# A change to a kernel

A Trainium2 kernel in Tile for eight cores. Each change is traced through the code before it is run; then its result is given, and at the end why.

## The inputs

From the reference program:

~~~python
kernel_name = 'mk_adj_resnorm_d4_adj_r2_037baf'
~~~

The reference program's inputs, by name, type and shape, before any split over the cores:

~~~text
x: bfloat16 [4096, 128]
adj: bfloat16 [4096, 4096]
L0_gnn_d_list: bfloat16 [3, 4096]
L0_gnn_weight: bfloat16 [128, 128]
L0_gnn_filt: bfloat16 [3, 4096]
L0_gnn_bias: bfloat16 [128]
L1_gnn_t: bfloat16 [1]
L1_gnn_alpha: bfloat16 [1]
L1_gnn_W: bfloat16 [128, 128]
L1_gnn_b: bfloat16 [128]
L2_gnn_W1: bfloat16 [128, 128]
L2_gnn_b1: bfloat16 [128]
L2_gnn_W2: bfloat16 [128, 128]
L2_gnn_b2: bfloat16 [128]
L3_gnn_W: bfloat16 [128, 256]
L3_gnn_b: bfloat16 [128]
~~~

## The kernel

This version passes the check below.

~~~python
import concourse.bass as bass
from concourse import mybir
BF = mybir.dt.bfloat16
F32 = mybir.dt.float32
U32 = mybir.dt.uint32
U16 = mybir.dt.uint16
ALU = mybir.AluOpType
AF = mybir.ActivationFunctionType
AX = mybir.AxisListType
C8 = ("core_a", "core_b", "hbm")
G8 = [list(range(8))]
NB = 4
R = 8
def input_shard_spec():
    return {
        "adj": (C8, None),
        "L0_gnn_d_list": (None, C8),
        "L0_gnn_filt": (None, C8),
    }
def kernel(tc, ins, outs):
    nc = tc.nc
    out = outs[0]
    V, S, T, P = nc.vector, nc.scalar, nc.tensor, nc.gpsimd
    with (
        tc.sbuf_pool(name="const", bufs=1) as cp,
        tc.sbuf_pool(name="work", bufs=4) as wp,
        tc.psum_pool(name="ps", bufs=4) as pp,
        tc.psum_pool(name="acc", bufs=2) as ap,
        tc.manual_schedule(),
    ):
        S.preload_act_table_set("natural_log_exp_and_others")
        def ps(shape, dt=F32):
            return pp.tile(shape, dt, name="ps", tag="ps")
        def accA(shape, dt=F32):
            return ap.tile(shape, dt, name="accA", tag="accA")
        def accB(shape, dt=F32):
            return ap.tile(shape, dt, name="accB", tag="accB")
        def acc4():
            return [accA([128, 128]), accA([128, 128]), accB([128, 128]), accB([128, 128])]
        def const(name, shape, dt=BF):
            return cp.tile(shape, dt, name=name)
        A = const("A", [128, R, NB, 512])
        adj = ins["adj"][:, :].rearrange("(p b) c -> p b c", b=NB)
        X0 = const("X0", [128, R, NB, 128])
        xsrc = ins["x"][:, :].rearrange("(r p b) f -> p r b f", r=R, b=NB)
        def load_a(r):
            nc.sync.dma_start(out=A[:, r], in_=adj[:, :, r * 512:(r + 1) * 512])
        def load_x(c):
            nc.sync.dma_start(out=X0[:, 2 * c:2 * c + 2], in_=xsrc[:, 2 * c:2 * c + 2])
        def load(name, shape, src):
            t = const(name, shape)
            nc.sync.dma_start(out=t[:], in_=src)
            return t
        for c in range(3):
            load_a(2 * c)
            load_x(c)
            load_a(2 * c + 1)
        load_a(6)
        load_x(3)
        W0 = load("W0", [128, 128], ins["L0_gnn_weight"][:, :])
        dl = load("dl", [128, 3, NB], ins["L0_gnn_d_list"][:, :].rearrange("k (p b) -> p k b", b=NB))
        fl = load("fl", [128, 3, NB], ins["L0_gnn_filt"][:, :].rearrange("k (p b) -> p k b", b=NB))
        alc = load("alc", [128, 1], ins["L1_gnn_alpha"][:].partition_broadcast(128))
        load_a(7)
        W1 = load("W1", [128, 128], ins["L1_gnn_W"][:, :])
        W3 = load("W3", [128, 256], ins["L3_gnn_W"][:, :])
        B0 = load("B0", [128, 128], ins["L0_gnn_bias"][:].partition_broadcast(128))
        W2a = load("W2a", [128, 128], ins["L2_gnn_W1"][:, :])
        W2b = load("W2b", [128, 128], ins["L2_gnn_W2"][:, :])
        b1r = load("b1r", [1, 128], ins["L2_gnn_b1"][:].rearrange("(o p) -> o p", o=1))
        B1 = load("B1", [128, 128], ins["L1_gnn_b"][:].partition_broadcast(128))
        B2 = load("B2", [128, 128], ins["L2_gnn_b2"][:].partition_broadcast(128))
        B3 = load("B3", [128, 128], ins["L3_gnn_b"][:].partition_broadcast(128))
        pid = nc.sync.partition_id()
        xloc = load("xloc", [128, NB, 128], ins["x"][bass.ds(pid * 512, 512), :].rearrange("(p b) f -> p b f", b=NB))
        warm = const("warm", [128, 512])
        V.memset(warm[:], 0.0)
        identf = const("identf", [128, 128], F32)
        P.memset(identf[:], 0.0)
        P.affine_select(out=identf[:], in_=identf[:], compare_op=ALU.not_equal, fill=1.0, base=0,
                        pattern=[[-1, 128]], channel_multiplier=1)
        ident = const("ident", [128, 128])
        V.tensor_copy(ident[:], identf[:])
        ones_f = const("ones_f", [128, 1], F32)
        V.memset(ones_f[:], 1.0)
        onesr = const("onesr", [1, 128])
        V.memset(onesr[:], 1.0)
        avg = const("avg", [128, 128])
        V.memset(avg[:], 2.0 ** -7)
        eps = const("eps", [128, 1], F32)
        V.memset(eps[:], 1e-5)
        for _ in range(8):
            wps = ps([128, 512])
            T.matmul(wps[:], warm[:, 0:128], warm[:], start=True, stop=True)
        XV, X1, X2, X3, ZG = ([const(f"{n}{b}", [128, R, 128]) for b in range(NB)] for n in ("XV", "X1", "X2", "X3", "ZG"))
        XR = [const(f"XR{b}", [128, R, 129]) for b in range(NB)]
        RA = const("RA", [128, 2, R, 128])
        XF = [const(f"XF{h}", [128, R, 2, 128]) for h in range(2)]
        stat = [const(f"stat{b}", [128, 128]) for b in range(NB)]
        P.memset(RA[:], -0.5)
        hp = const("hp", [128, NB, 4, 32])
        P.memset(hp[:], 0.0)
        P.memset(hp[:, :, :, 4:7], -0.5)
        masks = const("masks", [128, 3, 4], U32)
        for i, m in enumerate((0xFFF, 0x3F8, 0xC07)):
            P.memset(masks[:, i], m)
        iop = const("iop", [128, 1], F32)
        P.iota(iop[:], pattern=[[0, 1]], base=0, channel_multiplier=8, allow_small_or_imprecise_dtypes=True)
        ioh = const("ioh", [128, 4, 8], F32)
        P.iota(ioh[:], pattern=[[1024, 4], [1, 8]], base=0, channel_multiplier=0, allow_small_or_imprecise_dtypes=True)
        every = XV + X1 + X2 + X3 + ZG + XR + XF + [RA]
        AT = const("AT", [128, 32, 512])
        with tc.collective(replica_groups=G8, shared_outs=[t[:] for t in every], sems=7 * NB + 2 * NB) as cc:
            pool_sems = list(cc.sems)
            def send(dst, src, pat="R p f -> S p R f"):
                s = pool_sems.pop()
                cc.remote_dma_broadcast_einops(dst, src, remote_sem=s, repeat=pat)
                cc.wait_inc(s, 16, acquire=[dst])
            def wave(phases, step, extra=()):
                todo = []
                for p in phases:
                    for b in range(NB):
                        todo.append((p[1] + b * (p[2] if len(p) > 2 else step), len(todo), p[0], (b,)))
                for f, t in extra:
                    todo.append((t, len(todo), f, ()))
                for _, _, f, a in sorted(todo, key=lambda x: x[:2]):
                    f(*a)
            def keep_warm(n):
                wps = ps([128, 512])
                for _ in range(n):
                    T.matmul(wps[:], warm[:, 0:128], warm[:], start=True, stop=True)
            rsp = const("rsp", [128, NB, 4], F32)
            acc0 = accA([128, 512])
            def mm0(r):
                for jb in range(NB):
                    T.matmul(acc0[:], X0[:, r, jb], AT[:, r * 4 + jb, :],
                             start=(r == 0 and jb == 0), stop=(r == 7 and jb == 3))
            sc3 = const("sc3", [128, 3, NB], F32)
            scl = const("scl", [128, NB], F32)
            al = const("al", [128, 1], F32)
            oma = const("oma", [128, 1], F32)
            for r in range(R):
                for hb in range(2):
                    tp = ps([128, 2, 4, 128], BF)
                    for q in range(2):
                        for b in range(NB):
                            T.transpose(tp[:, q, b], A[:, r, b, bass.ds(2 * hb + q, 128, step=4)], ident[:])
                    dst = AT[:, r * 4 + 2 * hb:r * 4 + 2 * hb + 2, :]
                    src = tp[:].rearrange("p q b c -> p q (b c)")
                    V.tensor_copy(dst, src)
                if r > 0:
                    mm0(r - 1)
                if r % 2:
                    c = r // 2
                    for b in (1, 2, 3):
                        junk = wp.tile([128, 2, 512], BF, name="junk")
                        S.activation(junk[:], A[:, 2 * c:2 * c + 2, b], AF.Copy, accum_out=rsp[:, b, c:c + 1])
                    junk = wp.tile([128, 2, 512], BF, name="junk")
                    V.tensor_scalar(junk[:], A[:, 2 * c:2 * c + 2, 0], 1.0, 0.0, op0=ALU.mult, op1=ALU.add,
                                    accum_out=rsp[:, 0, c:c + 1])
            mm0(7)
            V.tensor_mul(sc3[:], dl[:], dl[:])
            V.tensor_mul(sc3[:], sc3[:], fl[:])
            V.tensor_add(scl[:], sc3[:, 0], sc3[:, 1])
            V.tensor_add(scl[:], scl[:], sc3[:, 2])
            v = const("v", [128, NB, 128])
            uT0 = const("uT0", [128, NB, 128])
            v_ps = {}
            def w0(b):
                S.copy(uT0[:, b], acc0[:, b * 128:(b + 1) * 128])
                v_ps[b] = ps([128, 128])
                T.matmul(v_ps[b][:], uT0[:, b], W0[:], start=True, stop=True)
            def w0v(b):
                V.tensor_scalar_mul(v[:, b], v_ps[b][:], scl[:, b:b + 1])
                send(XV[b][:], v[:, b])
            wave([(w0, 0), (w0v, 0.3)], 0.2)
            keep_warm(5)
            rs = const("rs", [128, NB], F32)
            V.reduce_sum(rs[:], rsp[:], axis=AX.X)
            V.tensor_copy(al[:], alc[:])
            V.tensor_scalar(oma[:], al[:], -1.0, 1.0, op0=ALU.mult, op1=ALU.add)
            lnr = const("lnr", [128, NB], F32)
            S.activation(lnr[:], rs[:], AF.Ln)
            dcol = const("dcol", [128, 3, NB], F32)
            dd = dcol[:, 0]
            S.activation(dd, lnr[:], AF.Exp, scale=-0.5)
            hln = const("hln", [128, NB], F32)
            nhln = const("nhln", [128, NB], F32)
            V.tensor_scalar_mul(hln[:], lnr[:], 0.5)
            V.tensor_scalar_mul(nhln[:], lnr[:], -0.5)
            deg = const("deg", [128, NB], F32)
            V.tensor_scalar(deg[:], rs[:], al[:, 0:1], oma[:, 0:1], op0=ALU.mult, op1=ALU.add)
            dz = const("dz", [128, NB], F32)
            V.tensor_single_scalar(dz[:], deg[:], 0.0, op=ALU.is_equal)
            ndz = const("ndz", [128, NB], F32)
            V.tensor_scalar(ndz[:], dz[:], -1.0, 1.0, op0=ALU.mult, op1=ALU.add)
            V.tensor_add(deg[:], deg[:], dz[:])
            ideg = const("ideg", [128, NB], F32)
            V.reciprocal(ideg[:], deg[:])
            V.tensor_mul(ideg[:], ideg[:], ndz[:])
            V.tensor_scalar_mul(dcol[:, 1], ideg[:], al[:, 0:1])
            V.tensor_scalar_mul(dcol[:, 2], ideg[:], oma[:, 0:1])
            WT1 = const("WT1", [128, 128])
            W3T = const("W3T", [128, 2, 128])
            dB = const("dB", [128, 3, 512], F32)
            def prep_w():
                pt = ps([128, 128], BF)
                T.transpose(pt[:], W1[:], ident[:])
                S.copy(WT1[:], pt[:])
                pt = ps([128, 2, 128], BF)
                for h in range(2):
                    T.transpose(pt[:, h], W3[:, h * 128:(h + 1) * 128], ident[:])
                S.copy(W3T[:], pt[:])
            def prep_rows(i):
                pdb = ps([128, 512])
                for b in range(NB):
                    T.matmul(pdb[:, b * 128:(b + 1) * 128], dcol[:, i, b:b + 1].broadcast_to([128, 128]), identf[:],
                             start=True, stop=True)
                S.copy(dB[:, i], pdb[:])
            E = []
            for k in range(2):
                for h in range(2):
                    e = A[:, 4 * k + 2 * h:4 * k + 2 * h + 2].rearrange("p r b c -> p (r b c)").bitcast(F32)
                    P.iota(e.bitcast(U32), pattern=[[1024, 2], [1, 8], [8, 128]], base=h * 2048, channel_multiplier=0)
                    E.append(e)
            class Norm:
                def stats(self, t):
                    self.t = t
                    self.st = wp.tile([128, 6], F32, name="st")
                    V.bn_stats(self.st[:], t)
                def rstd(self, bias=None):
                    self.mv = wp.tile([128, 2], F32, name="mv")
                    V.bn_aggr(self.mv[:], self.st[:])
                    rl = wp.tile([128, 1], F32, name="rl")
                    S.activation(rl[:], self.mv[:, 1:2], AF.Ln, bias=eps[:, 0:1])
                    if bias is not None:
                        self.rx = wp.tile([128, 1], F32, name="rx")
                        S.activation(self.rx[:], rl[:], AF.Exp, scale=-0.5, bias=bias)
                    self.rr = wp.tile([128, 1], F32, name="rr")
                    S.activation(self.rr[:], rl[:], AF.Exp, scale=-0.5)
                def apply(self, out_, scale=None, eng=V):
                    scale = self.rr if scale is None else scale
                    eng.tensor_scalar(out_, self.t, self.mv[:, 0:1], scale[:, 0:1], op0=ALU.subtract, op1=ALU.mult)
            def mm_t(acc_, Xc, jb):
                for r in range(R):
                    for b in range(NB):
                        T.matmul(acc_[b][:], Xc[jb][:, r], AT[:, r * 4 + jb, b * 128:(b + 1) * 128],
                                 start=(jb == 0 and r == 0), stop=False)
            def mm_t_last(acc_, Xc, b):
                for r in range(R):
                    T.matmul(acc_[b][:], Xc[3][:, r], AT[:, r * 4 + 3, b * 128:(b + 1) * 128],
                             start=False, stop=(r == R - 1))
            x1 = const("x1", [128, NB, 128])
            x1s = const("x1s", [128, NB, 128])
            nrm = {}
            prep_w()
            acc1 = acc4()
            for b in range(NB):
                T.matmul(acc1[b][:], ident[:], xloc[:, b], start=True, stop=False)
                T.matmul(acc1[b][:], avg[:], B0[:], start=False, stop=False)
            for jb in range(NB - 1):
                for r in range(R):
                    for b in range(NB):
                        T.matmul(acc1[b][:], AT[:, r * 4 + jb, b * 128:(b + 1) * 128], XV[jb][:, r],
                                 start=False, stop=False)
                if jb == 0:
                    prep_rows(2)
                    prep_rows(1)
                    prep_rows(0)
            def s1_mm(b):
                for r in range(R):
                    T.matmul(acc1[b][:], AT[:, r * 4 + 3, b * 128:(b + 1) * 128], XV[3][:, r],
                             start=False, stop=(r == R - 1))
            def s1_stats(b):
                nrm[b] = Norm()
                nrm[b].stats(acc1[b][:])
            def s1_rstd(b):
                nrm[b].rstd()
            def s1_out(b):
                nrm[b].apply(x1[:, b])
                send(X1[b][:], x1[:, b])
            wave([(s1_mm, 0, 0.5), (s1_stats, 0.75), (s1_rstd, 1.1), (s1_out, 1.85)], 0.6)
            keep_warm(5)
            x2 = const("x2", [128, NB, 128])
            xd = const("xd", [128, NB, 128])
            acc2 = acc4()
            mm_t(acc2, X1, 0)
            for b in range(NB):
                pt = ps([128, 128], BF)
                T.transpose(pt[:], x1[:, b], ident[:])
                V.tensor_mul(x1s[:, b], pt[:], dB[:, 2, b * 128:(b + 1) * 128])
            mm_t(acc2, X1, 1)
            mm_t(acc2, X1, 2)
            uTs, pss, ts_ = {}, {}, {}
            def s2_u(b):
                uTs[b] = wp.tile([128, 128], BF, name="uT")
                V.tensor_mul(uTs[b][:], acc2[b][:], dB[:, 1, b * 128:(b + 1) * 128])
                pss[b] = ps([128, 128])
                T.matmul(pss[b][:], avg[:], B1[:], start=True, stop=False)
                T.matmul(pss[b][:], x1s[:, b], WT1[:], start=False, stop=False)
            def s2_w(b):
                T.matmul(pss[b][:], uTs[b][:], WT1[:], start=False, stop=True)
            def s2_t(b):
                ts_[b] = wp.tile([128, 128], F32, name="t")
                V.scalar_tensor_tensor(ts_[b][:], pss[b][:], 0.0, x1[:, b], op0=ALU.max, op1=ALU.add)
            def t_stats(b):
                nrm[b] = Norm()
                nrm[b].stats(ts_[b][:])
            def s2_rstd(b):
                nrm[b].rstd(bias=nhln[:, b:b + 1])
            def s2_out(b):
                nrm[b].apply(xd[:, b], nrm[b].rx)
                send(X2[b][:], xd[:, b])
            wave([(lambda b: mm_t_last(acc2, X1, b), 0, 0.5), (s2_u, 0.7), (s2_w, 1.0), (s2_t, 1.4), (t_stats, 1.75), (s2_rstd, 2.1),
                  (s2_out, 2.85)], 0.93)
            keep_warm(5)
            for b in range(NB):
                nrm[b].apply(x2[:, b], eng=P)
            xd_d = nc.dram_tensor("xd_d", [4096, 128], BF)
            xd_v = xd_d[:, :].rearrange("(b p r) f -> b p r f", b=NB, r=R)
            for b in range(NB):
                nc.sync.dma_start(out=xd_v[b], in_=X2[b][:])
            acc3 = acc4()
            for jb in range(NB - 1):
                mm_t(acc3, X2, jb)
            zT = const("zT", [128, NB, 128])
            x2b = const("x2b", [128, NB, 128], F32)
            for b in range(NB):
                P.tensor_add(x2b[:, b], x2[:, b], B2[:])
            def s3_u(b):
                uTs[b] = wp.tile([128, 128], BF, name="uT")
                V.tensor_mul(uTs[b][:], acc3[b][:], dB[:, 0, b * 128:(b + 1) * 128])
            zbs = {}
            def s3_w(b):
                pss[b] = ps([128, 256])
                T.matmul(pss[b][:, 0:128], b1r[:], onesr[:], start=True, stop=False)
                T.matmul(pss[b][:, 0:128], W2a[:], uTs[b][:], start=False, stop=True)
            def s3_zb(b):
                zbs[b] = wp.tile([128, 128], F32, name="zb")
                S.copy(zbs[b][:], pss[b][:, 0:128])
            def s3_z(b):
                V.scalar_tensor_tensor(zT[:, b], pss[b][:, 0:128], 0.1, zbs[b][:], op0=ALU.mult, op1=ALU.max)
                send(ZG[b][:], zT[:, b])
            def s3_sq(b):
                zbs[b] = wp.tile([128, 128], F32, name="zsq")
                S.activation(zbs[b][:], zT[:, b], AF.Square)
            def s3_psq(b):
                T.matmul(pss[b][:, 128:129], zbs[b][:], ones_f[:], start=True, stop=True)
            r1s = {}
            def s3_h1(b):
                q = pss[b][:, 128:129].broadcast_to([128, 4])
                V.tensor_copy(hp[:, b, :, 0], q)
                V.tensor_scalar(hp[:, b, :, 3], q, 2.0 ** -22, 1e-10, op0=ALU.mult, op1=ALU.add)
            def s3_h2(b):
                r1s[b] = wp.tile([128, 4], F32, name="r1")
                V.tensor_sub(r1s[b][:], pss[b][:, 128:129].broadcast_to([128, 4]), hp[:, b, :, 0])
            def s3_h3(b):
                V.tensor_copy(hp[:, b, :, 1], r1s[b][:])
            def s3_h4(b):
                V.tensor_sub(hp[:, b, :, 2], r1s[b][:], hp[:, b, :, 1])
            def s3_tr(b):
                T.transpose(pss[b][:, 192:256].bitcast(BF), hp[:, b].rearrange("p g j -> p (g j)"), ident[:])
            def s3_ra(b):
                S.copy(stat[b][:], pss[b][:, 192:256].bitcast(BF))
                for rh in range(2):
                    g = 2 * (b % 2) + rh
                    send(RA[32 * g + 4:32 * g + 7, b // 2], stat[b][0:3])
            order = [(0, 0), (1, 0), (0, 1), (1, 1), (2, 0), (2, 1), (3, 0), (3, 1)]
            gs = {}
            def dist_z(s):
                b, h = order[s]
                gs[s] = g = [accB([128, 512]) if (2 * s + c // 2) % 3 == 2 else ps([128, 512]) for c in range(4)]
                if s > 1:
                    T.matmul(g[0][:], warm[:, 0:128], warm[:], start=True, stop=True)
                for c in range(4):
                    jb, rh = 2 * h + c // 2, c % 2
                    T.matmul(g[c][:], zT[:, b], ZG[jb][:, 4 * rh:4 * rh + 4].rearrange("p r f -> p (r f)"),
                             start=True, stop=False)
            def dist_n(s):
                b, h = order[s]
                e = E[(b % 2) * 2 + h]
                eh = e.bitcast(BF).rearrange("p (c two) -> p c two", two=2)
                g = gs[s]
                for c in range(4):
                    k, rh = 32 * c, c % 2
                    T.matmul(g[c][:], stat[b][k:k + 32],
                             RA[k:k + 32, h, 4 * rh:4 * rh + 4].rearrange("p r f -> p (r f)"),
                             start=False, stop=True, tile_position=(k, 0))
                for c in range(4):
                    S.copy(eh[:, c * 512:(c + 1) * 512, 1], g[c][:])
            def dist(s):
                dist_z(s)
                dist_n(s)
            def warm_a():
                wps = accA([128, 512])
                T.matmul(wps[:], warm[:, 0:128], warm[:], start=True, stop=True)
            wave([(lambda b: mm_t_last(acc3, X2, b), 0, 0.5), (s3_u, 0.7), (s3_w, 1.0), (s3_zb, 1.3), (s3_z, 1.55), (s3_sq, 1.85),
                  (s3_psq, 2.1), (s3_h1, 2.4), (s3_h2, 2.65), (s3_h3, 2.85), (s3_h4, 3.05), (s3_tr, 3.25), (s3_ra, 3.5)], 0.6,
                 extra=[(warm_a, 2.75), (warm_a, 3.1), (warm_a, 3.4), (warm_a, 3.75), (warm_a, 4.0), (warm_a, 4.5)])
            bits = const("bits", [128, NB, 3, 4], U32)
            Sk = const("Sk", [128, NB, 4], F32)
            d2 = const("d2", [128, NB], F32)
            xl = const("xl", [128, NB, 129])
            lob = const("lob", [128, NB, 4])
            hif = const("hif", [128, NB, 4], F32)
            oht = const("oht", [128, NB, 4, 128])
            cand = const("cand", [128, NB, 24], F32)
            top = const("top", [128, NB, 8], F32)
            gat = {}
            lps, ws = {}, {}
            rr24 = const("rr24", [128, 3, 8])
            acc5 = [accA([128, 2, 128]) for _ in range(2)]
            def biggest(s):
                b, h = order[s]
                e = E[(b % 2) * 2 + h]
                for half in range(2 if s in (0, 7) else 1):
                    w = 1024 if s in (0, 7) else 2048
                    n = ncand[b]
                    V.max(cand[:, b, n:n + 8], e[:, half * w:(half + 1) * w])
                    ncand[b] += 8
            ncand = [0] * NB
            def merge(b):
                last = b == NB - 1
                V.max(top[:, b], cand[:, b, 0:ncand[b]])
                ws[b] = wp.tile([128, 4], F32, name="w")
                V.tensor_scalar(ws[b][:], top[:, b, 0:4], -2.0, 1e-10, op0=ALU.mult, op1=ALU.max)
                V.tensor_tensor(bits[:, b], top[:, b, 0:4].bitcast(U32).unsqueeze(1).broadcast_to([128, 3, 4]), masks[:],
                                op=ALU.bitwise_and)
                if last:
                    V.tensor_copy(lob[:, b], bits[:, b, 1])
                else:
                    S.copy(lob[:, b], bits[:, b, 1])
                S.copy(hif[:, b], bits[:, b, 2])
            def chain(b):
                last = b == NB - 1
                w = ws[b]
                S.activation(w[:], w[:], AF.Ln)
                S.activation(w[:], w[:], AF.Exp, scale=0.5)
                ss = wp.tile([128, 1], F32, name="ss")
                S.activation(Sk[:, b], w[:], AF.Exp, scale=-0.5, accum_out=ss[:])
                S.activation(ss[:], ss[:], AF.Ln, bias=rs[:, b:b + 1])
                S.activation(d2[:, b:b + 1], ss[:], AF.Exp, scale=-0.5)
                S.activation(xl[:, b, 128:129], ss[:], AF.Exp, scale=-0.5, bias=hln[:, b:b + 1])
                if last:
                    V.tensor_scalar_mul(xl[:, b, 0:128], x2[:, b], d2[:, b:b + 1])
                else:
                    S.activation(xl[:, b, 0:128], x2[:, b], AF.Copy, scale=d2[:, b:b + 1])
                for k in range(4):
                    if k == (1 if b > 1 else 3):
                        send(XR[b][:], xl[:, b])
                    gat[b, k] = const(f"gt{b}{k}", [128, 128])
                    P.indirect_dma_start(gat[b, k][:], None, xd_d[:, :],
                                         bass.IndirectOffsetOnAxis(ap=bits[:, b, 0, k:k + 1], axis=0))
            def spread(b):
                lps[b] = ps([128, 512])
                for k in range(4):
                    T.matmul(lps[b][:, k * 128:(k + 1) * 128], lob[:, b, k:k + 1].broadcast_to([128, 128]), ident[:],
                             start=True, stop=True)
                if b < NB - 1:
                    lbs = wp.tile([128, 512], BF, name="lbs")
                    S.copy(lbs[:], lps[b][:])
                    lps[b] = lbs
            def onehot(b):
                V.tensor_scalar(oht[:, b].rearrange("p k i -> p (k i)"), lps[b][:], iop[:, 0:1], None, op0=ALU.is_equal)
            def mm5(jb):
                for r in range(R):
                    for h in range(2):
                        T.matmul(acc5[h][:].rearrange("p q i -> p (q i)"), XR[jb][:, r, 0:128],
                                 AT[:, r * 4 + jb, h * 256:(h + 1) * 256], start=(jb == 0 and r == 0), stop=False)
            for s in range(3):
                dist(s)
            biggest(0)
            dist(3)
            biggest(1)
            dist(4)
            biggest(2)
            merge(0)
            chain(0)
            dist(5)
            biggest(3)
            dist(6)
            merge(1)
            spread(0)
            chain(1)
            biggest(4)
            dist(7)
            spread(1)
            mm5(0)
            biggest(5)
            merge(2)
            chain(2)
            mm5(1)
            biggest(6)
            spread(2)
            mm5(2)
            S.copy(rr24[:, 0], XR[0][:, :, 128])
            S.copy(rr24[:, 1], XR[1][:, :, 128])
            S.copy(rr24[:, 2], XR[2][:, :, 128])
            biggest(7)
            merge(3)
            for b in range(3):
                onehot(b)
            spread(3)
            keep_warm(2)
            onehot(3)
            chain(3)
            M = const("M", [128, 16, 32], F32)
            V.tensor_tensor(M[:], ioh[:].rearrange("p b r -> p (b r)").unsqueeze(1).broadcast_to([128, 16, 32]),
                            hif[:].rearrange("p b k -> p (b k)").unsqueeze(2).broadcast_to([128, 16, 32]), op=ALU.is_equal)
            ohp = accB([128, 16, 24])
            prod = const("prod", [128, 16, 24], F32)
            wlate = const("wlate", [128, 16, 9], F32)
            wgt = const("wgt", [128, 16], F32)
            for n in range(16):
                T.matmul(ohp[:, n], oht[:, n // 4, n % 4], rr24[:].rearrange("p b r -> p (b r)"), start=True, stop=True)
            keep_warm(4)
            V.tensor_mul(prod[:], ohp[:], M[:, :, 0:24])
            V.reduce_sum(wlate[:, :, 8], prod[:], axis=AX.X)
            ohl = accB([128, 16, 8])
            for n in range(16):
                T.matmul(ohl[:, n], oht[:, n // 4, n % 4], XR[3][:, :, 128], start=True, stop=True)
            V.tensor_mul(wlate[:, :, 0:8], ohl[:], M[:, :, 24:32])
            V.reduce_sum(wgt[:], wlate[:], axis=AX.X)
            V.tensor_mul(wgt[:], wgt[:], Sk[:].rearrange("p b k -> p (b k)"))
            x3 = const("x3", [128, NB, 128])
            x3T = const("x3T", [128, NB, 128])
            for h in range(2):
                for r in range(R):
                    T.matmul(acc5[h][:].rearrange("p q i -> p (q i)"), XR[3][:, r, 0:128],
                             AT[:, r * 4 + 3, h * 256:(h + 1) * 256], start=False, stop=False)
            def s5_near(b):
                h, q = b // 2, b % 2
                for k in range(4):
                    dg = wp.tile([128, 128], BF, name="dg", tag=f"dg{k}")
                    if k == 3:
                        S.activation(dg[:], ident[:], AF.Copy, scale=wgt[:, 4 * b + k:4 * b + k + 1])
                    else:
                        V.tensor_scalar_mul(dg[:], ident[:], wgt[:, 4 * b + k:4 * b + k + 1])
                    T.matmul(acc5[h][:, q], gat[b, k][:], dg[:], start=False, stop=(q == 1 and k == 3))
            def s5_u(b):
                uTs[b] = wp.tile([128, 128], BF, name="uT")
                S.copy(uTs[b][:], acc5[b // 2][:, b % 2])
            def s5_w(b):
                pss[b] = ps([128, 128])
                T.matmul(pss[b][:], uTs[b][:], W2b[:], start=True, stop=True)
            def s5_t(b):
                ts_[b] = wp.tile([128, 128], F32, name="t")
                V.scalar_tensor_tensor(ts_[b][:], pss[b][:], d2[:, b:b + 1], x2b[:, b], op0=ALU.mult, op1=ALU.add)
            def s5_out(b):
                nrm[b].apply(x3[:, b])
                send(X3[b][:], x3[:, b])
            for b in range(NB):
                s5_near(b)
            wave([(s5_u, 0, 0.2), (s5_w, 0.3, 0.2), (s5_t, 0.7), (t_stats, 1.1), (s1_rstd, 1.45), (s5_out, 2.2)], 0.8)
            keep_warm(5)
            x4 = const("x4", [128, NB, 128])
            outv = out[:, :].rearrange("(r p h q) f -> h p r q f", r=R, h=2, q=2)
            acc6 = acc4()
            mm_t(acc6, X3, 0)
            for b in range(NB):
                pt = ps([128, 128], BF)
                T.transpose(pt[:], x3[:, b], ident[:])
                S.copy(x3T[:, b], pt[:])
            mm_t(acc6, X3, 1)
            mm_t(acc6, X3, 2)
            def s6_u(b):
                uTs[b] = wp.tile([128, 128], BF, name="uT")
                S.copy(uTs[b][:], acc6[b][:])
                pss[b] = ps([128, 128])
                T.matmul(pss[b][:], avg[:], B3[:], start=True, stop=False)
                T.matmul(pss[b][:], x3T[:, b], W3T[:, 0], start=False, stop=False)
            def s6_w(b):
                T.matmul(pss[b][:], uTs[b][:], W3T[:, 1], start=False, stop=True)
            def s6_t(b):
                ts_[b] = wp.tile([128, 128], F32, name="t")
                V.scalar_tensor_tensor(ts_[b][:], pss[b][:], 0.0, x3[:, b], op0=ALU.max, op1=ALU.add)
            def s6_out(b):
                h, q = b // 2, b % 2
                nrm[b].apply(x4[:, b])
                send(XF[h][:, :, q], x4[:, b])
                if b == 1:
                    nc.sync.dma_start(out=outv[0], in_=XF[0][:])
                elif b == 3:
                    nc.sync.dma_start(out=outv[1], in_=XF[1][:])
            wave([(lambda b: mm_t_last(acc6, X3, b), 0, 0.5), (s6_u, 0.7), (s6_w, 1.0), (s6_t, 1.4), (t_stats, 1.75), (s1_rstd, 2.1),
                  (s6_out, 2.85)], 0.75)
~~~

## The check

Each version is built for the chip and then run in the instruction-level simulator with its race detector on. The run must end, and the outputs must be finite and agree with the reference within bounds. A version can fail by a data race, a semaphore race, a deadlock, NaN or inf, wrong values, a read of memory that it has not written, or a refusal by the build. The simulator fills memory that was never written with NaN and refuses most reads of bytes that still belong to an earlier tile. Tile gives a tile its slot at its first write; tiles of one tag take their slots in the order in which the code first writes them, while other ready work may be reordered; a deadlock over slots is found when the kernel is built. The race detector takes semaphore waits and drains, with what follows from them, as order. Queue order serves between TensorE's matmuls and transposes, except in the row-tile case below; on another engine it does not order a compute instruction's write after an earlier compute instruction's read, whatever the distance. It also counts as data races, when nothing orders them, two engines on one PSUM bank and 32-partition quadrant, reads included; two matmuls from different row tiles of one tiling mode into one bank and quadrant; and two Pool instructions in which different Q7 cores both read or both write the same 16 partitions, the cores being counted from each operand's start partition. A wait on an engine's compute instruction covers its earlier compute instructions. Most reads of SBUF or PSUM bytes last written under another tensor's name are refused, padding included.

## Change 1, to the kernel above

~~~diff
--- before.py
+++ after.py
@@ -67,7 +67,7 @@
         B0 = load("B0", [128, 128], ins["L0_gnn_bias"][:].partition_broadcast(128))
         W2a = load("W2a", [128, 128], ins["L2_gnn_W1"][:, :])
         W2b = load("W2b", [128, 128], ins["L2_gnn_W2"][:, :])
-        b1r = load("b1r", [1, 128], ins["L2_gnn_b1"][:].rearrange("(o p) -> o p", o=1))
+        b1r = load("b1r", [128, 128], ins["L2_gnn_b1"][:].partition_broadcast(128))
         B1 = load("B1", [128, 128], ins["L1_gnn_b"][:].partition_broadcast(128))
         B2 = load("B2", [128, 128], ins["L2_gnn_b2"][:].partition_broadcast(128))
         B3 = load("B3", [128, 128], ins["L3_gnn_b"][:].partition_broadcast(128))
@@ -83,8 +83,6 @@
         V.tensor_copy(ident[:], identf[:])
         ones_f = const("ones_f", [128, 1], F32)
         V.memset(ones_f[:], 1.0)
-        onesr = const("onesr", [1, 128])
-        V.memset(onesr[:], 1.0)
         avg = const("avg", [128, 128])
         V.memset(avg[:], 2.0 ** -7)
         eps = const("eps", [128, 1], F32)
@@ -184,9 +182,9 @@
             dcol = const("dcol", [128, 3, NB], F32)
             dd = dcol[:, 0]
             S.activation(dd, lnr[:], AF.Exp, scale=-0.5)
-            hln = const("hln", [128, NB], F32)
+            sqr = const("sqr", [128, NB], F32)
+            S.activation(sqr[:], lnr[:], AF.Exp, scale=0.5)
             nhln = const("nhln", [128, NB], F32)
-            V.tensor_scalar_mul(hln[:], lnr[:], 0.5)
             V.tensor_scalar_mul(nhln[:], lnr[:], -0.5)
             deg = const("deg", [128, NB], F32)
             V.tensor_scalar(deg[:], rs[:], al[:, 0:1], oma[:, 0:1], op0=ALU.mult, op1=ALU.add)
@@ -279,7 +277,7 @@
             def s1_out(b):
                 nrm[b].apply(x1[:, b])
                 send(X1[b][:], x1[:, b])
-            wave([(s1_mm, 0, 0.5), (s1_stats, 0.75), (s1_rstd, 1.1), (s1_out, 1.85)], 0.6)
+            wave([(s1_mm, 0, 0.5), (s1_stats, 0.75), (s1_rstd, 1.4), (s1_out, 2.05)], 0.6)
             keep_warm(5)
             x2 = const("x2", [128, NB, 128])
             xd = const("xd", [128, NB, 128])
@@ -311,8 +309,8 @@
             def s2_out(b):
                 nrm[b].apply(xd[:, b], nrm[b].rx)
                 send(X2[b][:], xd[:, b])
-            wave([(lambda b: mm_t_last(acc2, X1, b), 0, 0.5), (s2_u, 0.7), (s2_w, 1.0), (s2_t, 1.4), (t_stats, 1.75), (s2_rstd, 2.1),
-                  (s2_out, 2.85)], 0.93)
+            wave([(lambda b: mm_t_last(acc2, X1, b), 0, 0.5), (s2_u, 0.7, 0.6), (s2_w, 1.0, 0.6), (s2_t, 1.4), (t_stats, 2.1), (s2_rstd, 2.96),
+                  (s2_out, 4.1)], 0.93)
             keep_warm(5)
             for b in range(NB):
                 nrm[b].apply(x2[:, b], eng=P)
@@ -330,10 +328,10 @@
             def s3_u(b):
                 uTs[b] = wp.tile([128, 128], BF, name="uT")
                 V.tensor_mul(uTs[b][:], acc3[b][:], dB[:, 0, b * 128:(b + 1) * 128])
+                pss[b] = ps([128, 256])
+                T.matmul(pss[b][:, 0:128], b1r[:], avg[:], start=True, stop=False)
             zbs = {}
             def s3_w(b):
-                pss[b] = ps([128, 256])
-                T.matmul(pss[b][:, 0:128], b1r[:], onesr[:], start=True, stop=False)
                 T.matmul(pss[b][:, 0:128], W2a[:], uTs[b][:], start=False, stop=True)
             def s3_zb(b):
                 zbs[b] = wp.tile([128, 128], F32, name="zb")
@@ -370,7 +368,7 @@
             def dist_z(s):
                 b, h = order[s]
                 gs[s] = g = [accB([128, 512]) if (2 * s + c // 2) % 3 == 2 else ps([128, 512]) for c in range(4)]
-                if s > 1:
+                for _ in range(0 if s < 2 else 2):
                     T.matmul(g[0][:], warm[:, 0:128], warm[:], start=True, stop=True)
                 for c in range(4):
                     jb, rh = 2 * h + c // 2, c % 2
@@ -394,9 +392,10 @@
             def warm_a():
                 wps = accA([128, 512])
                 T.matmul(wps[:], warm[:, 0:128], warm[:], start=True, stop=True)
-            wave([(lambda b: mm_t_last(acc3, X2, b), 0, 0.5), (s3_u, 0.7), (s3_w, 1.0), (s3_zb, 1.3), (s3_z, 1.55), (s3_sq, 1.85),
-                  (s3_psq, 2.1), (s3_h1, 2.4), (s3_h2, 2.65), (s3_h3, 2.85), (s3_h4, 3.05), (s3_tr, 3.25), (s3_ra, 3.5)], 0.6,
-                 extra=[(warm_a, 2.75), (warm_a, 3.1), (warm_a, 3.4), (warm_a, 3.75), (warm_a, 4.0), (warm_a, 4.5)])
+            wave([(lambda b: mm_t_last(acc3, X2, b), 0, 0.5), (s3_u, 0.7, 0.5), (s3_w, 1.0, 0.5), (s3_zb, 1.35, 0.5),
+                  (s3_z, 1.65, 0.5), (s3_sq, 2.05), (s3_psq, 2.75), (s3_h1, 3.05), (s3_h2, 3.25), (s3_h3, 3.45), (s3_h4, 3.65),
+                  (s3_tr, 3.9), (s3_ra, 4.2)], 0.55,
+                 extra=[(warm_a, 2.6), (warm_a, 2.9), (warm_a, 3.5), (warm_a, 4.0), (lambda: dist_z(0), 4.7)])
             bits = const("bits", [128, NB, 3, 4], U32)
             Sk = const("Sk", [128, NB, 4], F32)
             d2 = const("d2", [128, NB], F32)
@@ -419,38 +418,38 @@
                     V.max(cand[:, b, n:n + 8], e[:, half * w:(half + 1) * w])
                     ncand[b] += 8
             ncand = [0] * NB
-            def merge(b):
-                last = b == NB - 1
-                V.max(top[:, b], cand[:, b, 0:ncand[b]])
-                ws[b] = wp.tile([128, 4], F32, name="w")
-                V.tensor_scalar(ws[b][:], top[:, b, 0:4], -2.0, 1e-10, op0=ALU.mult, op1=ALU.max)
-                V.tensor_tensor(bits[:, b], top[:, b, 0:4].bitcast(U32).unsqueeze(1).broadcast_to([128, 3, 4]), masks[:],
-                                op=ALU.bitwise_and)
-                if last:
-                    V.tensor_copy(lob[:, b], bits[:, b, 1])
-                else:
-                    S.copy(lob[:, b], bits[:, b, 1])
-                S.copy(hif[:, b], bits[:, b, 2])
-            def chain(b):
-                last = b == NB - 1
-                w = ws[b]
-                S.activation(w[:], w[:], AF.Ln)
-                S.activation(w[:], w[:], AF.Exp, scale=0.5)
-                ss = wp.tile([128, 1], F32, name="ss")
-                S.activation(Sk[:, b], w[:], AF.Exp, scale=-0.5, accum_out=ss[:])
-                S.activation(ss[:], ss[:], AF.Ln, bias=rs[:, b:b + 1])
-                S.activation(d2[:, b:b + 1], ss[:], AF.Exp, scale=-0.5)
-                S.activation(xl[:, b, 128:129], ss[:], AF.Exp, scale=-0.5, bias=hln[:, b:b + 1])
-                if last:
+            def merge(b0, n):
+                for b in range(b0, b0 + n):
+                    V.max(top[:, b], cand[:, b, 0:ncand[b]])
+                bl = slice(b0, b0 + n)
+                V.tensor_scalar(w4[:, bl], top[:, bl, 0:4], -2.0, 1e-10, op0=ALU.mult, op1=ALU.max)
+                V.tensor_tensor(bits[:, bl], top[:, bl, 0:4].bitcast(U32).unsqueeze(2).broadcast_to([128, n, 3, 4]),
+                                masks[:].unsqueeze(1).broadcast_to([128, n, 3, 4]), op=ALU.bitwise_and)
+                if b0 == 3:
+                    V.tensor_copy(lob[:, bl], bits[:, bl, 1])
+            def chain(b0, n):
+                bl = slice(b0, b0 + n)
+                S.activation(w4[:, bl], w4[:, bl], AF.Ln)
+                S.activation(w4[:, bl], w4[:, bl], AF.Exp, scale=0.5)
+                for b in range(b0, b0 + n):
+                    S.activation(Sk[:, b], w4[:, b], AF.Exp, scale=-0.5, accum_out=ss[:, b:b + 1])
+                for b in range(b0, b0 + n):
+                    S.activation(ss[:, b:b + 1], ss[:, b:b + 1], AF.Ln, bias=rs[:, b:b + 1])
+                S.activation(d2[:, bl], ss[:, bl], AF.Exp, scale=-0.5)
+                if b0 < 3:
+                    S.copy(lob[:, bl], bits[:, bl, 1])
+                S.copy(hif[:, bl], bits[:, bl, 2])
+            def scaled(b0, n):
+                for b in range(b0, b0 + n):
                     V.tensor_scalar_mul(xl[:, b, 0:128], x2[:, b], d2[:, b:b + 1])
-                else:
-                    S.activation(xl[:, b, 0:128], x2[:, b], AF.Copy, scale=d2[:, b:b + 1])
-                for k in range(4):
-                    if k == (1 if b > 1 else 3):
-                        send(XR[b][:], xl[:, b])
+                    V.tensor_mul(xl[:, b, 128:129], d2[:, b:b + 1], sqr[:, b:b + 1])
+            def fetch(b, ks):
+                for k in ks:
                     gat[b, k] = const(f"gt{b}{k}", [128, 128])
                     P.indirect_dma_start(gat[b, k][:], None, xd_d[:, :],
                                          bass.IndirectOffsetOnAxis(ap=bits[:, b, 0, k:k + 1], axis=0))
+            w4 = const("w4", [128, NB, 4], F32)
+            ss = const("ss", [128, NB], F32)
             def spread(b):
                 lps[b] = ps([128, 512])
                 for k in range(4):
@@ -462,48 +461,60 @@
                     lps[b] = lbs
             def onehot(b):
                 V.tensor_scalar(oht[:, b].rearrange("p k i -> p (k i)"), lps[b][:], iop[:, 0:1], None, op0=ALU.is_equal)
-            def mm5(jb):
-                for r in range(R):
+            def mm5(jb, rs_=range(R)):
+                for r in rs_:
                     for h in range(2):
                         T.matmul(acc5[h][:].rearrange("p q i -> p (q i)"), XR[jb][:, r, 0:128],
                                  AT[:, r * 4 + jb, h * 256:(h + 1) * 256], start=(jb == 0 and r == 0), stop=False)
-            for s in range(3):
-                dist(s)
+            dist_n(0)
+            dist(1)
+            dist(2)
             biggest(0)
             dist(3)
             biggest(1)
             dist(4)
             biggest(2)
-            merge(0)
-            chain(0)
             dist(5)
             biggest(3)
+            merge(0, 2)
+            chain(0, 2)
+            fetch(0, (0, 1))
             dist(6)
-            merge(1)
-            spread(0)
-            chain(1)
             biggest(4)
+            scaled(0, 2)
+            send(XR[0][:], xl[:, 0])
+            send(XR[1][:], xl[:, 1])
+            fetch(0, (2, 3))
+            fetch(1, (0, 1, 2, 3))
             dist(7)
-            spread(1)
+            biggest(5)
+            merge(2, 1)
+            chain(2, 1)
+            fetch(2, (0,))
             mm5(0)
-            biggest(5)
-            merge(2)
-            chain(2)
+            biggest(6)
+            scaled(2, 1)
+            send(XR[2][:], xl[:, 2])
+            fetch(2, (1, 2, 3))
             mm5(1)
-            biggest(6)
-            spread(2)
-            mm5(2)
+            for b in range(3):
+                spread(b)
             S.copy(rr24[:, 0], XR[0][:, :, 128])
             S.copy(rr24[:, 1], XR[1][:, :, 128])
-            S.copy(rr24[:, 2], XR[2][:, :, 128])
             biggest(7)
-            merge(3)
+            merge(3, 1)
+            mm5(2, range(4))
+            spread(3)
+            mm5(2, range(4, 8))
             for b in range(3):
                 onehot(b)
-            spread(3)
-            keep_warm(2)
+            V.tensor_copy(rr24[:, 2], XR[2][:, :, 128])
             onehot(3)
-            chain(3)
+            chain(3, 1)
+            scaled(3, 1)
+            fetch(3, (0,))
+            send(XR[3][:], xl[:, 3])
+            fetch(3, (1, 2, 3))
             M = const("M", [128, 16, 32], F32)
             V.tensor_tensor(M[:], ioh[:].rearrange("p b r -> p (b r)").unsqueeze(1).broadcast_to([128, 16, 32]),
                             hif[:].rearrange("p b k -> p (b k)").unsqueeze(2).broadcast_to([128, 16, 32]), op=ALU.is_equal)
@@ -551,7 +562,7 @@
                 send(X3[b][:], x3[:, b])
             for b in range(NB):
                 s5_near(b)
-            wave([(s5_u, 0, 0.2), (s5_w, 0.3, 0.2), (s5_t, 0.7), (t_stats, 1.1), (s1_rstd, 1.45), (s5_out, 2.2)], 0.8)
+            wave([(s5_u, 0, 0.2), (s5_w, 0.3, 0.2), (s5_t, 0.7), (t_stats, 1.3), (s1_rstd, 2.0), (s5_out, 3.0)], 0.8)
             keep_warm(5)
             x4 = const("x4", [128, NB, 128])
             outv = out[:, :].rearrange("(r p h q) f -> h p r q f", r=R, h=2, q=2)
@@ -582,5 +593,5 @@
                     nc.sync.dma_start(out=outv[0], in_=XF[0][:])
                 elif b == 3:
                     nc.sync.dma_start(out=outv[1], in_=XF[1][:])
-            wave([(lambda b: mm_t_last(acc6, X3, b), 0, 0.5), (s6_u, 0.7), (s6_w, 1.0), (s6_t, 1.4), (t_stats, 1.75), (s1_rstd, 2.1),
-                  (s6_out, 2.85)], 0.75)
+            wave([(lambda b: mm_t_last(acc6, X3, b), 0, 0.5), (s6_u, 0.7), (s6_w, 1.0), (s6_t, 1.4), (t_stats, 1.95), (s1_rstd, 2.6),
+                  (s6_out, 3.55)], 0.75)
~~~

### Trace

1. Hunks in order.
   - `b1r` becomes [128,128] by partition broadcast, and `onesr` goes.
   - `hln` is replaced by `sqr`.
   - Wave times change for stages 1, 2, 3, 5 and 6.
   - `s3_u` now takes `pss[b]` (tag ps) and starts it with `b1r` and `avg`.
   - `dist_z` issues two warm matmuls for s > 1.
   - `dist_z(0)` moves into the stage 3 wave at 4.7.
   - `merge` and `chain` take ranges and use new consts `w4` and `ss`. `scaled` and `fetch` are split out.
   - `mm5` takes a row range, the calls are reordered, and one `keep_warm(2)` goes.

2. Bias. `T.matmul(pss[b][:, 0:128], b1r[:], avg[:], start=True, stop=False)` gives, at output row p, the sum over 128 partitions of b1[p]·2^-7, which is b1[p]. `avg` is memset on all 128 partitions and `b1r` is loaded on all 128. The value equals the old rank-one product. No other line names `onesr`.

3. `sqr`. `S.activation(sqr[:], lnr[:], AF.Exp, scale=0.5)` is sqrt(rs). The old column 128 was exp(-0.5·ln s + 0.5·ln rs). The new one is `d2`·`sqr`, the same number. `hln` had one reader, now removed. `nhln` stays for `s2_rstd`.

4. Stage 1 and 2 times. In stage 2, `mm_t_last` runs at 0, 0.5, 1.0, 1.5 and `s2_u` at 0.7, 1.3, 1.9, 2.5, each after its own. `s2_t` runs at 1.4, 2.33, 3.26, 4.19, so at most two `pss` tiles are live at a time in code order, which the four ps slots hold, with no other ps tile in that wave. Tags uT, t, st, mv, rl, rx and rr each have four buffers for four b. `x2` reads `t`, `mv` and `rr` after the wave, before a fifth tile of those tags. Stages 1, 5 and 6 keep stats before rstd before out. Closed.

5. Stage 3 per b.
   - u is at 0.7+0.5b, w 1.0, zb 1.35, z 1.65, each with step 0.5.
   - With step 0.55: sq 2.05, psq 2.75, h1 3.05, h2 3.25, h3 3.45, h4 3.65, tr 3.9, ra 4.2.
   - For b=3: mm_t_last 1.5, u 2.2, z 3.15, sq 3.7, psq 4.4, tr 5.55, ra 5.85. Order within each b holds.
   - `warm_a` at 2.6 takes accA after `s3_u(1)` at 1.2 has read `acc3[1]`.

6. Does `dist_z(0)` at 4.7 find its slots? For s=0, `(2 * s + c // 2) % 3` is 0, 0, 1, 1, so all four g tiles use tag ps. Its four slots hold `pss[0..3]`.
   - `pss[0]` is last read by `s3_ra(0)` at 4.2, so g[0] can start.
   - `pss[1]` is released by `s3_ra(1)` at 4.75, whose transpose at 4.45 is already ahead on TensorE.
   - `pss[2]` needs `s3_tr(2)` at 5.0, and `pss[3]` needs `s3_tr(3)` at 5.55. Both are TensorE instructions written after g[2] and g[3].

7. Is that a cycle? On a TensorE queue held strictly to code order it is: g[2] waits for `s3_ra(2)`, which waits for `s3_tr(2)` behind g[2]. The check says only first writes of one tag keep code order, while other ready work may be reordered. `s3_tr(2)` writes an existing tile, its inputs `hp[:, 2]` come from VectorE, and no ps first write lies between. It may go ahead of the blocked g[2], then `s3_ra(2)` frees the slot, and likewise for b=3. The block is under `tc.manual_schedule()`, whose effect on this is not printed. By the stated rule there is no cycle, and this remains the largest doubt.

8. Data of `dist_z(0)`: order[0] is (0, 0), so it reads `zT[:, 0]`, `ZG[0]` and `ZG[1]`. These are sent at 1.65 and 2.15 on every core, before 4.7. `dist_n(0)` later accumulates with `start=False` into the same banks, and nothing else starts a group there meanwhile. `stat[0]` and `RA` keep their writers.

9. Candidates. biggest(0) adds 16 to b=0 and biggest(2) 8, making 24. biggest(1) and (3) give b=1 16. `merge(0, 2)` follows biggest(3). b=2 has 16 after biggest(5), and b=3 has 8+16=24 after biggest(7). `cand` holds 24. E reuse: dist(4) overwrites E[0] after biggest(0), dist(5) E[1] after biggest(2), dist(6) E[2] after biggest(1), dist(7) E[3] after biggest(3). Each overwrite is emitted after its read, so Tile sees the dependence.

10. `merge` operands. For n=2, `bits[:, bl]` is [128,2,3,4]. `top` broadcasts at dim 2 and `masks` at dim 1, so the result matches the old per-b form. The Trainium skill counts channels apart from the step/count pairs and gives tensor_tensor three-dimensional patterns, so three free dims fit.

11. `chain`. `w4` is written by `merge` before the Ln. `ss` columns come from `accum_out` before their Ln. `d2[:, bl]` follows, and `hif` and `lob` are written for every b (b=3's `lob` by VectorE). `scaled` fills all 129 columns of `xl` before each send. `w4` and `ss` are bound before the first call.

12. Sends: XV, X1, X2, ZG, XR, X3 and XF take 4 each, RA 8: 36, equal to `7 * NB + 2 * NB`. The order is the same on all cores. `fetch` covers k 0..3 for each b once, after `bits`, and `gat` names stay unique.

13. Tail slots. dist(7) uses accB for c=0,1 and ps for c=2,3. `spread(0..2)` are each copied to `lbs` (four buffers). `spread(3)` holds one ps tile until `onehot(3)`. `mm5(2)` in two halves covers rows 0..7, with start only at jb 0. `rr24[:, 2]` is written before `ohp`, and `hif[:, 3]` before M. Removed w, ss and `onesr` tiles offset the added consts.

14. Weighing. Values, races and semaphores close. The riskiest access is the first write of g[2] in `dist_z(0)`, closed by the allowed reordering of `s3_tr(2)` ahead of it. If code order is kept strictly, it would be a slot deadlock at build. A pass is the forecast.

Verdict before the run: it passes the check (chance of passing: 66 in 100).

### Result

The version deadlocked.

~~~text
concourse.bass_interp.DeadlockException: Deadlock detected!
Tile ps_1215 (needed by I-1219, InstMatmult from kernel.py::375) is waiting for a slot of tag 'ps' (without tag= or offset=, a tile's tag is its name) of pool 'ps' (bufs=4); all of that tag's slots are held by ps_1144, ps_1156, ps_1213, ps_1214.
If the tiles on a line above must be live at the same time, raise bufs= for their tag or give some of them another tag.
Core 0, ins I-1220, InstMatmult from kernel.py::375 deadlocked waiting for instruction I-1219, InstMatmult from kernel.py::375 to start in instruction I-1220
Core 0, ins I-1229, InstMatmult from kernel.py::360 deadlocked waiting for instruction I-1220, InstMatmult from kernel.py::375 to start in instruction I-1229
Core 0, ins I-1232, InstTensorCopy from kernel.py::362 deadlocked waiting for instruction I-1229, InstMatmult from kernel.py::360 to complete in instruction I-1232
Core 0, ins I-1233, InstRemoteDMABroadcastHostgenTriggerAnt from kernel.py::115 deadlocked waiting for instruction I-1232, InstTensorCopy from kernel.py::362 to complete in instruction I-1233
Core 0, ins I-1234, InstRemoteWaitInc from kernel.py::116 deadlocked waiting for instruction I-1233, InstRemoteDMABroadcastHostgenTriggerAnt from kernel.py::115 to complete in instruction I-1234
Core 0, ins I-1235, InstRemoteDMABroadcastHostgenTriggerAnt from kernel.py::115 deadlocked waiting for instruction I-1232, InstTensorCopy from kernel.py::362 to complete in instruction I-1235
Core 0, ins I-1235, InstRemoteDMABroadcastHostgenTriggerAnt from kernel.py::115 deadlocked waiting for instruction I-1234, InstRemoteWaitInc from kernel.py::116 to start in instruction I-1235
Core 0, ins I-1236, InstRemoteWaitInc from kernel.py::116 deadlocked waiting for instruction I-1235, InstRemoteDMABroadcastHostgenTriggerAnt from kernel.py::115 to complete in instruction I-1236
[cut]
~~~

## Trying a fix

Step 7's strict-order cycle: I-1219 first writes g[2] (ps_1215); ps_1144 and ps_1156 are `pss[2]` and `pss[3]`, while I-1229, `s3_tr(2)`, sits behind I-1220. The 4.7 entry causes it. g[2] and g[3] need slots already free: accB's, last read by `s3_u(2)` and `s3_u(3)`. The message is cut.

~~~diff
--- before.py
+++ after.py
@@ -368,5 +368,6 @@
             def dist_z(s):
                 b, h = order[s]
-                gs[s] = g = [accB([128, 512]) if (2 * s + c // 2) % 3 == 2 else ps([128, 512]) for c in range(4)]
+                gs[s] = g = [accB([128, 512]) if (c > 1 if s == 0 else (2 * s + c // 2) % 3 == 2) else ps([128, 512])
+                             for c in range(4)]
                 for _ in range(0 if s < 2 else 2):
                     T.matmul(g[0][:], warm[:, 0:128], warm[:], start=True, stop=True)
~~~

At 4.7 both `acc3` tiles of accB have been read, and g[0] and g[1] wait only for `s3_ra(0)` and `s3_ra(1)`, whose transposes are ahead on TensorE. The bank count stays eight. `dist(1)` reuses accB after `dist_n(0)` is written and its copies can run. The remaining risk is a second fault in the reordered tail that the deadlock hid; every wait found there points backwards, so a pass is more likely. Chance of passing: 84 in 100.

The patched version passed the check.

The run confirms that the deadlock goes once g[2] and g[3] take slots whose last readers do not depend on later TensorE work. The slot of g[1] is still freed by `s3_ra(1)`, a ScalarE copy written after the call, and that wait is harmless because its transpose is ahead. The run tells nothing of a chip, where the patched version was not run. The patch adds no wait around `s3_tr`, and `dist_z(0)` keeps its place at 4.7. It gives up ps tiles for g[2] and g[3] of s=0, so `dist_z(1)`, whose c=0 and 1 take accB, now reuses those slots after `dist_n(0)` copies them. No other place needs mending.

## Why change 1 failed

The rule comes from the message: inside `tc.manual_schedule()` TensorE kept code order, so a first write blocked on a slot also blocks every TensorE instruction written after it. A slot whose last reader depends on one of those never comes free if that first write needs it. In the original kernel `dist(0)` came after the whole wave, so every `s3_tr` preceded it.

On a chip. The build stops while the instructions are being ordered, so no program exists and nothing reaches a chip.

The trace in hindsight. Step 7 failed. Step 6 counted the slots correctly and step 7 wrote out the exact cycle, then dropped it: "It may go ahead of the blocked g[2]". The permission to reorder ready work was read as a promise, while the kernel prints `tc.manual_schedule()` around everything, and the `wave` times place each call by hand.

The message shows the transpose waiting for the first write of g[3] to start, so no overtaking took place. Step 7's "no ps first write lies between" is false as well: that first write of g[3] lies between g[2] and `s3_tr(2)`. The Trainium skill's TensorE page also limits the queue's reordering to LDWEIGHTS; matmuls start in program order.

Step 14 rested its forecast on the same assumption. Step 8's "before 4.7" holds as code order: the `cc.wait_inc(s, 16, acquire=[dst])` in each send holds no engine, but makes this core's later reads of `ZG` wait for the count. The counts of 36 sends and 24 candidates hold.

To carry over. When a call is moved earlier inside a hand-ordered `tc.manual_schedule()` block, count for each first write of a tag the slots whose last use is, or depends on, work written later on the engine that makes the write. If it needs one of those slots, the order deadlocks.
